# A change to a kernel

A Trainium2 kernel in raw Bass. Each change is traced through the code before it is run; then its result is given, and at the end why.

## The inputs

From the reference program:

~~~python
kernel_name = 'mk_prb_d2_jaxref_r4_d24a75'
~~~

The reference program's inputs, by name, type and shape:

~~~text
L0_attn_x: float32 [2, 2048, 256]
L0_attn_Wq: float32 [256, 256]
L0_attn_bq: float32 [256]
L0_attn_Wk: float32 [256, 256]
L0_attn_bk: float32 [256]
L0_attn_Wv: float32 [256, 256]
L0_attn_bv: float32 [256]
L0_attn_gamma: float32 [256]
L0_attn_beta: float32 [256]
L0_ffn_Wr: float32 [256, 8]
L0_ffn_br: float32 [8]
L0_ffn_W1: float32 [8, 256, 256]
L0_ffn_b1: float32 [8, 256]
L0_ffn_W2: float32 [8, 256, 256]
L0_ffn_b2: float32 [8, 256]
L1_attn_w_qkv: float32 [256, 768]
L1_attn_w_proj: float32 [256, 256]
L1_ffn_router_weight: float32 [16, 256]
L1_ffn_e_bias: float32 [16]
L1_ffn_gate_w: float32 [16, 128, 256]
L1_ffn_up_w: float32 [16, 128, 256]
L1_ffn_down_w: float32 [16, 256, 128]
L1_ffn_sh_gate_w: float32 [256, 256]
L1_ffn_sh_up_w: float32 [256, 256]
L1_ffn_sh_down_w: float32 [256, 256]
~~~

## The kernel

This version passes the check below. Parts that the changes do not touch are left out, as marked.

~~~python
from contextlib import ExitStack
import concourse.bass as bass
from concourse import mybir
P = 128
ALU = mybir.AluOpType
ACT = mybir.ActivationFunctionType
AX = mybir.AxisListType
F32 = mybir.dt.float32
BF16 = mybir.dt.bfloat16
I32 = mybir.dt.int32
U32 = mybir.dt.uint32
class Steps:
    def __init__(self, eng, sem, base=0):
        self.eng, self.sem, self.base, self.n = eng, sem, base, 0
# ... lines 15 to 24 left out
    def __init__(self, eng, sem, lanes, base=0):
        self.eng, self.sem, self.base, self.n = eng, sem, base, 0
# ... lines 27 to 42 left out
def wait(eng, sem, value):
    if not (isinstance(value, int) and value <= 0):
        eng.wait_ge(sem, value)
# ... lines 46 to 107 left out
    sem = lambda name: nc.alloc_semaphore(name=name)
# ... lines 109 to 268 left out
def project_and_ffn(nc, xn_dram, w, shared, qs_dram, ks_dram, vs_dram, ffn_dram, B, T, C, HEADS, HV, ctx):
    sb = lambda name, shape, dt=F32: ctx.enter_context(nc.sbuf_tensor(name, shape, dt))
    ps = lambda name, shape, dt=F32: ctx.enter_context(nc.psum_tensor(name, shape, dt))
    sem = lambda name: nc.alloc_semaphore(name=name)
    K = C // P
    CH = 512
    TT = CH // P
    NCH = T // CH
    D = C // HEADS
    E = w["Wr"].shape[1]
# ... lines 279 to 333 left out
    N = B * NCH
# ... lines 335 to 523 left out
def attention(nc, qs_dram, ks_dram, vs_dram, kbias_dram, mask_dram, att_dram, slots_dram, B, T, C, HEADS, HV, ctx):
    sb = lambda name, shape, dt=F32: ctx.enter_context(nc.sbuf_tensor(name, shape, dt))
    ps = lambda name, shape, dt=F32: ctx.enter_context(nc.psum_tensor(name, shape, dt))
    sem = lambda name: nc.alloc_semaphore(name=name)
# ... lines 528 to 628 left out
    NZ, XW = 24, slots_dram.shape[1]
    NSLOT = slots_dram.shape[0] // P
    TOP_K = 4
# ... lines 632 to 639 left out
    with nc.Block() as block:
# ... lines 641 to 670 left out
        def _(pool):
# ... lines 672 to 688 left out
            for g in range(NSLOT // NZ):
# ... lines 690 to 694 left out
                pool.dma_start(slots_dram.rearrange("(n p) c -> p n c", p=P)[:, g * NZ:(g + 1) * NZ, :], zero[:]).then_inc(filled, 16)
# ... lines 696 to 827 left out
def join_and_project(nc, x_dram, xn_dram, att_dram, ffn_dram, gamma, beta, x1_dram, rows_dram, turned_dram, wqkv, router_w, QT, KT,
# ... lines 829 to 831 left out
    sem = lambda name: nc.alloc_semaphore(name=name)
    K, TT = C // P, 4
    CH = TT * P
    NCH = T // CH
# ... lines 836 to 847 left out
    NR, E = prob.shape[1], prob.shape[2]
# ... lines 849 to 856 left out
    pl = ps("e_pl", [P, NR, E])
# ... lines 858 to 874 left out
    N, DEPTH = B * NCH, 6
    place = lambda a, u, s: a.rearrange("(n p) c -> p n c", p=P)[:, bass.ds((u + s * NCH) * TT, TT), :]
    with nc.Block() as block:
        @block.sync
        def _(sp):
# ... lines 880 to 883 left out
            def load_attention(n, u, s):
                wait(sp, o_ok, n - 1)
                sp.dma_start(xn[:, s], place(xn_dram, u, s)).then_inc(in_ok[s], 16)
                for q in range(NQ):
                    sp.dma_start(at[:, s, q], att_dram[:, s * NQ + q, bass.ds(u * TT, TT), :]).then_inc(in_ok[s], 16)
            def load_rest(n, u, s):
                wait(sp, x1_ok, n - 1)
                sp.dma_start(x[:, s], place(x_dram, u, s)).then_inc(rest_in[s], 16)
                sp.dma_start(ff[:, s], place(ffn_dram, u, s)).then_inc(rest_in[s], 16)
# ... lines 893 to 911 left out
        def _(act):
# ... lines 913 to 932 left out
            def store(n, u, s):
                act.wait_ge(x1_ok, n + 1)
                act.dma_start(place(x1_dram, u, s), x1[:, s]).then_inc(x1_out[s], 16)
            def store_normed(n, u, s):
                act.wait_ge(y1_ok, n + 1)
                act.dma_start(place(rows_dram, u, s), y1[:, s]).then_inc(y1_out[s], 16)
# ... lines 939 to 1054 left out
    sem = lambda name: nc.alloc_semaphore(name=name)
# ... lines 1056 to 1142 left out
def kernel3(nc, qbd, KT, V1, tbd, e_bias, comb, rank, picked, GR, TOPG, TOPK, SCALE, T, M, NPR, ctx):
    sb = lambda name, shape, dt=F32: ctx.enter_context(nc.sbuf_tensor(name, shape, dt))
    ps = lambda name, shape, dt=F32: ctx.enter_context(nc.psum_tensor(name, shape, dt))
    sem = lambda name: nc.alloc_semaphore(name=name)
# ... lines 1147 to 1170 left out
    NR, E = comb.shape[1], comb.shape[2]
    EG = E // GR
    eb = sb("r_eb", [P, E])
    sc = sb("r_sc", [P, NR, E])
    tmp = sb("r_tmp", [P, 2, NR, E])
    gs = sb("r_gs", [P, NR, GR])
    s1 = sb("r_s1", [P, NR])
    chain, r_in, picked_ok = sem("r_chain"), sem("r_in"), sem("r_picked_ok")
    DEPTH = 4
    with nc.Block() as block:
# ... lines 1181 to 1254 left out
        def _(dve):
# ... lines 1256 to 1263 left out
            def group_scores():
                dve.wait_ge(r_in, 16)
                both(tt, sc[:], comb[:], eb[:].unsqueeze(1).to_broadcast([P, NR, E]), ALU.add)
# ... lines 1267 to 1278 left out
            def count(val, n, items):
                for i0 in items:
                    for after in (True, False):
# ... lines 1282 to 1286 left out
                        for l, i, cols in part:
                            me = val[:, :, i:i + 1].to_broadcast([P, NR, cols.stop - cols.start])
# ... lines 1289 to 1294 left out
            def choose_groups():
                start_ranks(GR)
                count(gs[:], GR, range(0, GR, 2))
                chosen(GR, TOPG)
                both(tt, groups, groups, rank[:, 1, :, 0:GR].unsqueeze(3).to_broadcast([P, NR, GR, EG]), ALU.mult)
                start_ranks(E)
            def weights():
                chosen(E, TOPK)
                lanes.join(0)
                nc.vector.tensor_copy(picked[:], rank[:, 1]).then_inc(picked_ok, 1)
                both(tt, comb[:], comb[:], rank[:, 1], ALU.mult)
                both(nc.vector.tensor_reduce, s1[:], comb[:], AX.X, ALU.add)
                both(ts, s1[:], s1[:], 1e-20, None, ALU.add)
                both(nc.vector.reciprocal, s1[:], s1[:])
                both(ts, s1[:], s1[:], SCALE, None, ALU.mult)
                both(tt, comb[:], comb[:], over(s1[:], E), ALU.mult)
                lanes.join(0)
            def route(n, bm, r):
                if n == 0:
                    group_scores()
                elif n == 1:
                    choose_groups()
                elif n < 2 + E // 2:
                    count(sc[:], E, [2 * (n - 2)])
                elif n == 2 + E // 2:
                    weights()
            def maximum(n, bm, r):
                s = r % 2
                for h in range(2):
                    wait(dve, s3_ok, n * 2 + (h + 1))
                    nc.vector.tensor_reduce(nmh[:, s, h:h + 1], p3[:, h * HT:(h + 1) * HT], AX.X, ALU.max,
                                            negate=True).then_inc(mh_ok, 1)
                wait(dve, ex_ok, n * 2 - 2)
                wait(dve, mh_ok, n * 2 + 2)
                nc.vector.tensor_tensor(nmx[:, s:s + 1], nmh[:, s, 0:1], nmh[:, s, 1:2], ALU.min).then_inc(mx_ok, 1)
            def take_values(n, bm, r):
                wait(dve, u_ok, n + 1)
                wait(dve, w_ok, n)
                nc.vector.tensor_copy(ttb[:], pu[:]).then_inc(uc_ok, 1)
            def divide(n, bm, r):
                s = r % 2
                wait(dve, ex_ok, n * 2 + 2)
                nc.vector.tensor_tensor(rs[:, s:s + 1], sums[:, s, 0:1], sums[:, s, 1:2], ALU.add).then_inc(rs_ok, 1)
                wait(dve, rs_ok, n * 2 + 1)
                nc.vector.reciprocal(rs[:, s:s + 1], rs[:, s:s + 1]).then_inc(rs_ok, 1)
                wait(dve, rs_ok, n * 2 + 2)
                wait(dve, w_ok, n + 1)
                nc.vector.tensor_scalar(tsc[:], pw[:, 0:32], rs[:, s:s + 1], None, ALU.mult).then_inc(ts_ok, 1)
                wait(dve, ts_ok, n + 1)
                dst = tbd[:, bass.ds(n, 1), :][:, 0]
                nc.vector.tensor_tensor(dst.rearrange("p (h d) -> p h d", h=2), tsc[:].rearrange("p (h d) -> p h d", h=2),
                                        over(bmask[:], 16), ALU.mult).then_inc(o_ok, 1)
            staggered(dve, NPR, DEPTH, [(1, maximum), (3, divide), (2, take_values), (2, route)], 4)
            dve.wait_ge(picked_ok, 1)
def scatter(nc, dst, index, src):
    return nc.gpsimd.indirect_dma_start(out=dst, out_offset=bass.IndirectOffsetOnAxis(ap=index.bitcast(U32), axis=0), in_=src,
                                        in_offset=None)
def inverse(nc, KTb, Vb, VTb, tbd, W, comb, rank, picked, place, share, owner, rows_dram, xrows, slots_dram, early, TOPK, NPR, ITERS,
            ctx):
    sb = lambda name, shape, dt=F32: ctx.enter_context(nc.sbuf_tensor(name, shape, dt))
    ps = lambda name, shape, dt=F32: ctx.enter_context(nc.psum_tensor(name, shape, dt))
    sem = lambda name: nc.alloc_semaphore(name=name)
    NG, M = NPR // 4, VTb.shape[2]
    two = [slice(h * M, (h + 1) * M) for h in range(2)]
    At, X = (sb(f"i_{n}", [P, NPR, M]) for n in ("At", "X"))
    B3 = sb("i_B3", [P, NPR, M])
    eye = sb("i_eye", [P, M])
    eyes = sb("i_eyes", [P, 3, M])
    NR, E = comb.shape[1], comb.shape[2]
    NT = owner.shape[1]
    C = xrows.shape[2] - 16
    chain = sem("r_chain2")
    below, ones = sb("r_below", [P, P], BF16), sb("r_ones", [P, P], BF16)
    keep = sb("r_keep", [P, E, NR])
    fours = sb("r_fours", [P, NR], I32)
    steps_ = sb("r_steps", [P, NR])
    tiles_i = sb("r_tiles_i", [1, NT], I32)
    tiles_f = sb("r_tiles_f", [1, NT])
    total, ahead, until = (sb(f"r_{n}", [P, E, NR]) for n in ("total", "ahead", "until"))
    full, ends, start = (sb(f"r_{n}", [P, E]) for n in ("full", "ends", "start"))
    one_e = sb("r_one_e", [P, E])
    by = sb("r_by", [P, NR, E])
    placef = sb("r_placef", [P, TOPK, NR])
    before = sb("r_before", [1, NT, E])
    ownerf = sb("r_ownerf", [1, NT])
    consts, counted, taken, place_ok, tag_ok, sent = (sem(f"r_{n}") for n in ("consts", "counted", "taken", "place_ok", "tag_ok", "sent"))
    chain_p = sem("r_chain_p")
    pm = ps("i_pm", [P, 2 * NG, 4 * P])
    pq = pm[:, :, 0:4 * M].rearrange("p b (k m) -> p b k m", m=M)
    id0, eye_ok, mm_ok, dv_ok, ac_ok, w_ok = (
        sem(f"i_{n}") for n in ("id0", "eye_ok", "mm_ok", "dv_ok", "ac_ok", "w_ok"))
    rows_in = [sem(f"r_rows_in{i}") for i in range(2)]
    with nc.Block() as block:
        @block.sync
        def _(sp):
            for i in range(2):
                half = slice(i * NR // 2, (i + 1) * NR // 2)
                sp.dma_start(xrows[:, half, 0:C], rows_dram.rearrange("(n p) c -> p n c", p=P)[:, half]).then_inc(rows_in[i], 16)
        @block.gpsimd
        def _(pool):
            nc.gpsimd.memset(eye[:], 0.0).then_inc(id0, 1)
            for h in range(2):
                pool.wait_ge(id0, h + 1)
                nc.gpsimd.affine_select(out=eye[:], in_=eye[:], compare_op=ALU.not_equal, fill=1.0, base=-h * M,
                                        pattern=[[-1, M]], channel_multiplier=1).then_inc(id0, 1)
            pool.wait_ge(id0, 3)
            for i, v in enumerate((7.0, 15.0, 13.0)):
                nc.gpsimd.tensor_scalar(eyes[:, i, :], eye[:], v, None, ALU.mult).then_inc(eye_ok, 1)
            step = Steps(pool, chain_p)
            step(nc.gpsimd.memset(below[:], 1.0))
            step(nc.gpsimd.affine_select(out=below[:], in_=below[:], compare_op=ALU.is_gt, fill=0.0, base=0,
                                         pattern=[[1, P]], channel_multiplier=-1))
            step(nc.gpsimd.memset(ones[:], 1.0))
            step(nc.gpsimd.memset(one_e[:], 1.0))
            step(nc.gpsimd.memset(keep[:], 1.0))
            step(nc.gpsimd.memset(keep[:, :, 0:1], 0.0))
            step(nc.gpsimd.iota(fours[:], pattern=[[P, NR]], base=0, channel_multiplier=0))
            step(nc.gpsimd.iota(tiles_i[:], pattern=[[1, NT]], base=0, channel_multiplier=0))
            step(nc.gpsimd.tensor_copy(steps_[:], fours[:]))
            nc.gpsimd.tensor_copy(tiles_f[:], tiles_i[:]).then_inc(consts, 1)
            nc.gpsimd.memset(xrows[:, :, C:], 0.0).then_inc(tag_ok, 1)
            pool.wait_ge(place_ok, 1)
            pool.wait_ge(tag_ok, 1)
            for k in range(-(-early // NR)):
                if k:
                    pool.wait_ge(sent, 16 * k * NR)
                nc.gpsimd.iota(xrows[:].bitcast(I32)[:, :, C:C + 1], pattern=[[P * TOPK, NR], [1, 1]], base=k,
                               channel_multiplier=TOPK).then_inc(tag_ok, 1)
                pool.wait_ge(tag_ok, k + 2)
# ... lines 1424 to 1429 stand in the diff
        def _(pe):
            def iteration(it):
                plan = ((KTb, Vb), (Vb, KTb), (At, X), (At, X), (VTb, B3), (B3, VTb))
                for i, (lhs, rhs) in enumerate(plan):
                    for g in range(NG):
                        dv = {0: 0, 1: 0, 2: 1, 3: 2, 4: 3, 5: 3}[i]
                        ac = {0: 0, 1: 0, 2: 1, 3: 1, 4: 1, 5: 1}[i]
                        if it == 0 and i == 1 and g == 0:
                            pe.wait_ge(taken, 1)
                        if dv == 0:
                            wait(pe, dv_ok, it * (3 * NG))
                            wait(pe, ac_ok, it * (3 * NG))
                        else:
                            pe.wait_ge(dv_ok, it * (3 * NG) + ((dv - 1) * NG + g + 1))
                            pe.wait_ge(ac_ok, it * (3 * NG) + ((ac - 1) * NG + g + 1))
                        if i == 5:
                            pe.wait_ge(dv_ok, it * (3 * NG) + (2 * NG + g + 1))
                        for k in range(4):
                            n = g * 4 + k
                            for h in two:
                                mm = nc.tensor.matmul(pq[h, (i % 2) * NG + g, k, :], lhs[h, n, :], rhs[h, n, :],
                                                      start=True, stop=True, tile_position=(h.start, h.start))
                        mm.then_inc(mm_ok, 1)
            pe.wait_ge(consts, 1)
            flat = picked[:].rearrange("p t e -> p (t e)")
            nc.tensor.matmul(pm[:, 2 * NG - 2], below[:], flat, start=True, stop=True)
            nc.tensor.matmul(pm[:, 2 * NG - 1], ones[:], flat, start=True, stop=True).then_inc(counted, 1)
            for it in range(ITERS):
                iteration(it)
            pe.wait_ge(ac_ok, ITERS * 3 * NG)
            pe.wait_ge(dv_ok, ITERS * 3 * NG)
            for n in range(NPR):
                for h in two:
                    mm = nc.tensor.matmul(pm[h, 0, n * 32:(n + 1) * 32], VTb[h, n, :], tbd[h, n, :], start=True, stop=True,
                                          tile_position=(h.start, h.start))
            mm.then_inc(w_ok, 1)
        @block.scalar
        def _(act):
            for it in range(ITERS):
                for i, dst, scale in ((1, At, 1.0), (4, Vb, 0.25), (5, VTb, 0.25)):
                    for g in range(NG):
                        act.wait_ge(mm_ok, it * (6 * NG) + (i * NG + g + 1))
                        nc.scalar.activation(dst[:, g * 4:g * 4 + 4, :], pq[:, (i % 2) * NG + g], ACT.Copy,
                                             scale=scale).then_inc(ac_ok, 1)
            act.wait_ge(w_ok, 1)
            nc.scalar.copy(W[:].rearrange("p n e -> p (n e)"), pm[:, 0]).then_inc(ac_ok, 1)
            act.wait_ge(ac_ok, ITERS * 3 * NG + 1)
        @block.vector
        def _(dve):
            dve.wait_ge(eye_ok, 3)
            lanes = Lanes(dve, chain, 2)
            tt, ts = nc.vector.tensor_tensor, nc.vector.tensor_scalar
            def both(operation, *operands):
                lanes.join(1)
                lanes(0, operation, *operands)
                lanes.last[1] = lanes.last[0]
            turned = lambda a: a.rearrange("p t e -> p e t")
            def count_ahead():
                dve.wait_ge(counted, 1)
                dve.wait_ge(consts, 1)
                as_rows = lambda a: a.rearrange("p (t e) -> p t e", e=E)
                both(nc.vector.tensor_copy, total[:], turned(as_rows(pm[:, 2 * NG - 1])))
                both(nc.vector.tensor_copy, ahead[:], turned(as_rows(pm[:, 2 * NG - 2])))
                lanes.join(0)
                dve.sem_inc(taken, 1)
                pairs = lambda a: a.rearrange("p e t -> p (e t)")
                both(nc.vector.tensor_tensor_scan, pairs(until[:]), pairs(keep[:]), pairs(total[:]), 0.0, ALU.mult, ALU.add)
                both(tt, ahead[:], ahead[:], until[:], ALU.add)
                both(tt, ahead[:], ahead[:], total[:], ALU.subtract)
            def count_tiles():
                both(tt, total[:], until[:, :, NR - 1:NR].to_broadcast([P, E, NR]),
                     steps_[:].unsqueeze(1).to_broadcast([P, E, NR]), ALU.is_gt)
                both(nc.vector.tensor_reduce, full[:], total[:], AX.X, ALU.add)
                both(nc.vector.tensor_tensor_scan, ends[:], one_e[:], full[:], 0.0, ALU.mult, ALU.add)
                both(tt, start[:], ends[:], full[:], ALU.subtract)
                both(ts, start[:], start[:], float(P), None, ALU.mult)
                both(tt, ahead[:], ahead[:], over(start[:], NR), ALU.add)
            def of_choice(dst, val, k):
                both(nc.vector.scalar_tensor_tensor, by[:], rank[:, 0], float(k), val, ALU.is_equal, ALU.mult)
                both(nc.vector.tensor_reduce, dst, by[:], AX.X, ALU.add)
            def find_places():
                for k in range(TOPK):
                    of_choice(placef[:, k], ahead[:].rearrange("p e t -> p t e"), k)
                both(nc.vector.tensor_copy, place[:], placef[:])
                lanes.join(0)
                dve.sem_inc(place_ok, 1)
# ... lines 1516 to 1540 left out
def kernel1(nc, QT, KS, W, wproj, x1_dram, x2_dram, load_ahead, place, xrows, slots_dram, early, B, T, C, M, D, ctx):
    sb = lambda name, shape, dt=F32: ctx.enter_context(nc.sbuf_tensor(name, shape, dt))
    ps = lambda name, shape, dt=F32: ctx.enter_context(nc.psum_tensor(name, shape, dt))
    sem = lambda name: nc.alloc_semaphore(name=name)
# ... lines 1545 to 1548 left out
    N, DEPTH = B * NT, 8
# ... lines 1550 to 1567 left out
    tag_ok, sent = sem("k_tag_ok"), sem("k_sent")
    TOPK, NR = place.shape[1], place.shape[2]
# ... lines 1570 to 1574 left out
    with nc.Block() as block:
# ... lines 1576 to 1589 left out
        def _(pool):
# ... lines 1591 to 1597 left out
            per = -(-(TOPK * NR - early) // N)
            def send(n, u, s):
                for i in range(early + n * per, min(early + n * per + per, TOPK * NR)):
                    k, t = i // NR, i % NR
                    if t == 0:
                        wait(pool, sent, 16 * (i - early))
                        nc.gpsimd.iota(xrows[:].bitcast(I32)[:, :, C:C + 1], pattern=[[P * TOPK, NR], [1, 1]], base=k,
                                       channel_multiplier=TOPK).then_inc(tag_ok, 1)
                        pool.wait_ge(tag_ok, k - early // NR + (early % NR == 0))
                    scatter(nc, slots_dram, place[:, k, t:t + 1], xrows[:, t, :]).then_inc(sent, 16)
# ... lines 1608 to 1612 left out
            wait(pool, sent, 16 * (TOPK * NR - early))
# ... lines 1614 to 1701 left out
def experts(nc, turned_dram, gu, d, w_in, share, owner, y4_space, acc_space, slots_dram, parts_dram, x2_dram, out_dram, N, C, I, E, NSH,
            TOPK, ctx):
    sb = lambda name, shape, dt=F32: ctx.enter_context(nc.sbuf_tensor(name, shape, dt))
    sem = lambda name: nc.alloc_semaphore(name=name)
    K, CH, TT = C // P, 512, 4
    NCH, NR = N // CH, N // P
    NS = owner.shape[1]
    NU = NS // 2
    XW = slots_dram.shape[1]
# ... lines 1711 to 1727 left out
    py = ps[:, 4:8].rearrange("p (s b) (t c) -> p s (b t) c", s=2, c=C)
# ... lines 1729 to 1746 left out
    with nc.Block() as block:
        @block.sync
        def _(sp):
            for n in range(NU):
# ... lines 1751 to 1753 left out
                sp.dma_start(xr[:, n % RB], tiled(slots_dram)[:, 2 * n:2 * n + 2, :]).then_inc(xr_in[n % RB], 16)
# ... lines 1755 to 1771 left out
        def _(pool):
            set_identity(nc, pool, ident, id0, id_ok)
            for n in range(NU + 3):
# ... lines 1775 to 1779 left out
                if m >= 0:
                    pool.wait_ge(yr_ok, m + 1)
                    pool.wait_ge(kept, m + 1)
                    for i in range(2):
                        scatter(nc, parts_dram, tags[:, 2 * m + i:2 * m + i + 1], yr[:, m % YB, i, :]).then_inc(back[m % YB], 16)
# ... lines 1785 to 1936 left out
def two_layers(nc, x, Wq, bq, Wk, bk, Wv, bv, gamma, beta, Wr, br, W1, b1, W2, b2, w_qkv, w_proj, router_wT, e_bias,
               gate_w, up_w, down_w, sh_gate_w, sh_up_w, sh_down_w, out):
    B, T, C = x.shape
    N = B * T
# ... lines 1941 to 1945 left out
    E, GROUPS, TOP_GROUPS, TOP_K, SCALE = 16, 4, 2, 4, 2.5
    I = gate_w.shape[2]
# ... lines 1948 to 1960 left out
    XW = C + 16
# ... lines 1962 to 1977 left out
    with nc.cleanup_on_exit():
        with ExitStack() as layer:
            place = layer.enter_context(nc.sbuf_tensor("place", [P, TOP_K, N // P], I32))
# ... lines 1981 to 1983 left out
            with ExitStack() as lm:
# ... lines 1985 to 1988 left out
                xrows = sb("x_rows", [P, N // P, XW])
                KT = xrows[:].rearrange("p n c -> p (n c)")[:, 0:B * C // P * T].rearrange("p (a t) -> p a t", t=T)
                with ExitStack() as k23:
# ... lines 1992 to 2012 left out
                    with ExitStack() as c:
                        inverse(nc, *stacked, tbd, W, comb, rank, picked, place, share, owner, rows_dram, xrows, slots, EARLY, TOP_K, NPR, ITERS, c)
                gu, d, w_in, load = expert_weights(nc, gate_w, up_w, down_w, sh_gate_w, sh_up_w, sh_down_w, C, I, E, NSH, lm)
                with ExitStack() as c:
                    kernel1(nc, QT, KS, W, w_proj, x1, x2, load, place, xrows, slots, EARLY, B, T, C, M, DA, c)
                with ExitStack() as c:
                    experts(nc, turned, gu, d, w_in, share, owner, xrows, QT, slots, parts, x2, flat(out), N, C, I, E, NSH, TOP_K, c)
# ... lines 2020 to 2030 left out
    I = a['L1_ffn_gate_w'].shape[1]
# ... lines 2032 to 2048 left out
~~~

## The check

Each version is built for the chip and then run in the instruction-level simulator with its race detector on. The run must end, and the outputs must be finite and agree with the reference within bounds. A version can fail by a data race, a semaphore race, a deadlock, NaN or inf, wrong values, a read of memory that it has not written, or a refusal by the build. The simulator fills memory that was never written with NaN and refuses most reads of bytes that still belong to an earlier tile.

## Change 1, to the kernel above

~~~diff
--- before.py
+++ after.py
@@ -1424,6 +1424,8 @@
                 for t in range(min(NR, early - k * NR)):
                     if k == 0 and t % (NR // 2) == 0:
                         pool.wait_ge(rows_in[t // (NR // 2)], 16)
+                    if k * NR + t >= 2:
+                        pool.wait_ge(sent, 16 * (k * NR + t - 1))
                     scatter(nc, slots_dram, place[:, k, t:t + 1], xrows[:, t, :]).then_inc(sent, 16)
             pool.wait_ge(sent, 16 * early)
         @block.tensor
~~~

### Trace

1. The diff has one hunk, in `inverse`, Pool block, inside the loop over `t`. Before each scatter with `k * NR + t >= 2` it adds `pool.wait_ge(sent, 16 * (k * NR + t - 1))`. It touches semaphore `r_sent`, the indices `k` and `t`, and the issue time of the scatters from `xrows[:, t, :]` to `slots_dram`. No buffer, bank, shape or operand changes.

2. Sizes. `pm` is `[P, 2 * NG, 4 * P]`, so one of its banks holds 512 fp32 columns, and `matmul(pm[:, 2 * NG - 2], below[:], flat, ...)` fills one with NR*E columns. With `E = 16` that gives NR = 32. `early` comes in as `EARLY`, whose value is left out. Below, i = k*NR + t numbers the scatters, and each increments `sent` by 16.

3. Can the new wait starve? At i = 0 and i = 1 it is skipped. At i = 2 it wants 16, with scatters 0 and 1 issued, which total 32. At i = 17 it wants 256, with 17 issued, total 272. At the last, i = early-1, it wants 16*(early-2), with 16*(early-1) issued. Every target lies below what is already issued on the same queue, and no scatter waits on a later Pool instruction. No deadlock arises here.

4. Neighbours on Pool. For t = 0 and t = 16 at k = 0, `pool.wait_ge(rows_in[t // (NR // 2)], 16)` comes first. `rows_in[1]` is met by the SP load, which does not depend on Pool. For k = 1, t = 0, `pool.wait_ge(sent, 16 * k * NR)` already asked for 512, and the new wait asks for 16*31 = 496, which is already satisfied. The iota and `tag_ok` wait then sit between as before. These places are harmless.

5. Which increments can meet the wait at i = 2? The question is whether `sent >= 16` identifies scatter 0. Before it, scatter 0 and scatter 1 were issued back to back with no wait on `sent` between them. Both carry `.then_inc(sent, 16)`. The Trainium skill's DMA page states that the 16 is made of separate +1 writes from engines that finish independently, and that two DMAs in flight sharing one semaphore can let a wait for the first pass on completions of the second. So 15 from scatter 0 and 1 from scatter 1, or 8 and 8, also meet 16. The wait is satisfiable by different increments.

6. Does anything order scatter 0's increments before scatter 1's? Both leave from the Pool queue, but the same page says that nothing orders DMAs across the 16 engines, and issue order is not completion order. No other wait stands between them: at t = 1 the condition `>= 2` is false, and `rows_in` is tested only at t = 0 and 16. Nothing closes the suspicion.

7. A middle trip, i = 10: the wait is for 144. At i = 9 the wait was for 128. Scatters up to 9 are issued, total 160. Reaching 144 leaves 16 missing, and those may belong to scatter 8, to scatter 9, or to both. The ambiguity repeats at every trip with two scatters outstanding. It is absent only at t = 0 of k >= 1, where the full count was already met.

8. Comparison with the waits printed around it. `pool.wait_ge(sent, 16 * k * NR)` asks for everything issued so far: at k = 1, 32 scatters and 512. `pool.wait_ge(sent, 16 * early)` is also the full total. Both can be met only by all increments. The two halves of the row load use two semaphores, `rows_in[0]` and `rows_in[1]`, so each wait of 16 has one source. The new wait is the first on `sent` asking for less than the outstanding total.

9. Does the ambiguity harm data? `xrows[:, t, :]` is only read by the scatters, and the tag column is rewritten after the full-count wait of `16 * k * NR`. `place` is not rewritten in the printed code of this phase. The final `16 * early` still covers all. So no data race, NaN or wrong value follows, and the values would agree. The fault is in the semaphore itself.

10. Weighing: no operand or space problem, no starvation, no data hazard. What remains is the partial count on a semaphore shared by two DMAs in flight, first at k = 0, t = 2, present by structure rather than by a rare schedule. A race detector that checks whether a wait is met by a unique set of increments should report it there. The residual doubt is whether it treats DMAs of one Pool queue as completing in order, which the Trainium skill denies. The forecast is a semaphore race.

Verdict before the run: it fails with a semaphore race (chance of passing: 20 in 100).

### Result

The version failed with a semaphore race.

~~~text
SemaphoreRace: Pool (I-19712) waits for semaphore $181 r_sent >= 16, which can be met by Pool (I-19706) (incremented it to 16) and also by Pool (I-19709) (incremented it to 32): on hardware the wait may pass after either.
~~~

## Trying a fix

Steps 5 and 6 found this fault. Pool I-19712 is the wait at i = 2 for `r_sent` 16; I-19706 is scatter 0 and I-19709 scatter 1, either of which can meet it. Alternating scatters need separate semaphores, each waited at its full issued count.

~~~diff
--- before.py
+++ after.py
@@ -1380,4 +1380,5 @@
     consts, counted, taken, place_ok, tag_ok, sent = (sem(f"r_{n}") for n in ("consts", "counted", "taken", "place_ok", "tag_ok", "sent"))
     chain_p = sem("r_chain_p")
+    sent = [sent, sem("r_sent1")]
     pm = ps("i_pm", [P, 2 * NG, 4 * P])
     pq = pm[:, :, 0:4 * M].rearrange("p b (k m) -> p b k m", m=M)
@@ -1418,5 +1419,6 @@
             for k in range(-(-early // NR)):
                 if k:
-                    pool.wait_ge(sent, 16 * k * NR)
+                    for q in range(2):
+                        wait(pool, sent[q], 16 * ((k * NR + 1 - q) // 2))
                 nc.gpsimd.iota(xrows[:].bitcast(I32)[:, :, C:C + 1], pattern=[[P * TOPK, NR], [1, 1]], base=k,
                                channel_multiplier=TOPK).then_inc(tag_ok, 1)
@@ -1425,8 +1427,10 @@
                     if k == 0 and t % (NR // 2) == 0:
                         pool.wait_ge(rows_in[t // (NR // 2)], 16)
-                    if k * NR + t >= 2:
-                        pool.wait_ge(sent, 16 * (k * NR + t - 1))
-                    scatter(nc, slots_dram, place[:, k, t:t + 1], xrows[:, t, :]).then_inc(sent, 16)
-            pool.wait_ge(sent, 16 * early)
+                    i = k * NR + t
+                    if i >= 2:
+                        pool.wait_ge(sent[i % 2], 16 * (i // 2))
+                    scatter(nc, slots_dram, place[:, k, t:t + 1], xrows[:, t, :]).then_inc(sent[i % 2], 16)
+            for q in range(2):
+                wait(pool, sent[q], 16 * ((early + 1 - q) // 2))
         @block.tensor
         def _(pe):
~~~

Scatter i waits for every earlier scatter of its parity, so only scatter i-1 can still be in flight, and each wait asks for its semaphore's full total. The two waits before a new iota and at the end still cover all scatters, for odd `early` too. The main risk is one more semaphore: `r_sent` is already $181, later phases allocate more, and the core has 256. A pass is likely. Chance of passing: 87 in 100.

The patched version passed the check.

The run confirms that the two alternating semaphores remove the reported race and that the build accepts one more semaphore, the risk the forecast named; the patched version was not run on a chip. The patch cures the fault and keeps up to two scatters in flight, so nothing of the change is given up. No run tested the waits before the iota or at the end alone. The printed waits on `sent` in `kernel1` ask for full totals and need no mending.

## Why change 1 failed

A DMA increment that a wait did not count is safe only when it is ordered after the wait or after the increments counted, or when the waiting engine already knows that that much has landed, for instance because it has waited for it. Scatter 1's is ordered after neither. Before the change every wait on `sent` asked for the full total.

On a chip (not run) the early pass only lets a further scatter start; in the printed code no data depends on the ambiguous wait: only the checker objects.

The trace in hindsight. The forecast was right, and steps 5 and 6 decided it. Step 7 is false twice. "those may belong to scatter 8, to scatter 9, or to both" is too narrow: earlier waits were ambiguous too, so the missing 16 may also lie in scatter 7 or before. "absent only at t = 0 of k >= 1" misses t = 1: with NR = 32, i = 33 asks for 512, already met by the wait at k = 1 (if `early` reaches that far; its value is left out). The result settles step 10's doubt: the checker does not treat Pool DMAs as completing in order. Step 9's absence of data harm follows from the code, not from a run. The patched version passed, so the check found no further fault in it.

To carry over. When a wait is added to limit DMAs in flight, check that it asks for the full total issued so far on its semaphore. If it asks for less, either its engine must already know that at least that much has landed, for instance because it has waited for it, as at i = 32, or every increment already issued but not counted must be ordered after the counted ones, for instance by an earlier wait for these, as at i = 33. Where neither holds, another DMA can fill the count: ask for the full total, or give each in-flight slot its own semaphore.
